# A change to a kernel

A Trainium2 kernel in Tile for eight cores. Each change is traced through the code before it is run; then its result is given, and at the end why.

## The inputs

From the reference program:

~~~python
kernel_name = 'mk_seq_preln_d1_jaxref_r4_b1bb38'
~~~

The reference program's inputs, by name, type and shape, before any split over the cores:

~~~text
L0_attn_q_x: bfloat16 [4, 2048, 256]
L0_attn_ln1_w: bfloat16 [256]
L0_attn_ln1_b: bfloat16 [256]
L0_attn_wq: bfloat16 [256, 256]
L0_attn_bq: bfloat16 [256]
L0_attn_wk: bfloat16 [256, 256]
L0_attn_bk: bfloat16 [256]
L0_attn_wv: bfloat16 [256, 256]
L0_attn_bv: bfloat16 [256]
L0_attn_wo: bfloat16 [256, 256]
L0_attn_bo: bfloat16 [256]
L0_attn_ln2_w: bfloat16 [256]
L0_attn_ln2_b: bfloat16 [256]
L0_attn_fc_w: bfloat16 [256, 1024]
L0_attn_fc_b: bfloat16 [1024]
L0_attn_proj_w: bfloat16 [1024, 256]
L0_attn_proj_b: bfloat16 [256]
L0_ffn_gate_w: bfloat16 [8, 256]
L0_ffn_gate_b: bfloat16 [8]
L0_ffn_expert_w: bfloat16 [8, 256, 256]
L0_ffn_expert_b: bfloat16 [8, 256]
~~~

## The kernel

This version passes the check below.

~~~python
import numpy as np
import concourse.bass as bass
from concourse import mybir
BF = mybir.dt.bfloat16
F32 = mybir.dt.float32
U32 = mybir.dt.uint32
ALU = mybir.AluOpType
ACTF = mybir.ActivationFunctionType
AX = mybir.AxisListType
PE = mybir.EngineType.PE
NB = 4
NR = 8
TOK = 256
EPS = 1e-5
BIG = float(2.0 ** 120)
def input_shard_spec():
    return {"L0_attn_q_x": (None, ("core_a", "core_b", "hbm"), None)}
def _pattern():
    pat = np.zeros((128, 2, 8), np.float32)
    for p in range(128):
        b = p % 32 - 16
        if 0 <= b < 8:
            pat[p, 1, b] = 1.0
            pat[p, 0, :] = -BIG
            pat[p, 0, b] = 0.0
    return pat
def kernel(tc, ins, outs):
    nc = tc.nc
    g = {k.replace("L0_", ""): v for k, v in ins.items()}
    x_d = g["attn_q_x"]
    out_d = outs[0]
    V, S, P, T = nc.vector, nc.scalar, nc.gpsimd, nc.tensor
    ident_d = nc.inline_tensor(np.eye(128, dtype=np.float32), name="ident_c")
    pat_d = nc.inline_tensor(_pattern().reshape(128, 16), name="pat_c")
    fT_dram = [nc.dram_tensor(f"fT_s{b}", [4, 128, TOK], BF) for b in range(NB)]
    v_dram = [nc.dram_tensor(f"v_s{b}", [16, 8, 32, 17], BF) for b in range(NB)]
    a_dram = [nc.dram_tensor(f"a_s{b}", [16, 8, 32, 16], BF) for b in range(NB)]
    with (
        tc.sbuf_pool(name="const", bufs=1) as cp,
        tc.sbuf_pool(name="work", bufs=3) as wp,
        tc.sbuf_pool(name="keep", bufs=1) as kp,
        tc.psum_pool(name="ps", bufs=8) as pp,
    ):
        def psum(dt=F32):
            return pp.tile([128, 512 if dt == F32 else 1024], dt, name="ps", tag="ps")
        Y = nc.sync
        xs = [kp.tile([128, 2, 256], BF, name=f"x{b}") for b in range(NB)]
        def load_x(b):
            Y.dma_start(out=xs[b][:], in_=x_d[b, :, :].rearrange("(p t) d -> p t d", t=2))
        identf = cp.tile([128, 128], F32, name="identf")
        pat32 = cp.tile([128, 2, 8], F32, name="pat32")
        wq_s = cp.tile([128, 2, 3, 256], BF, name="wqkv_raw")
        def col(eng, name, k):
            t = cp.tile([128, k], BF, name=name + "_col")
            eng.dma_start(out=t[:], in_=g[name][:].rearrange("(k p) -> p k", p=128))
            return t
        load_x(0)
        S.dma_start(out=pat32[:], in_=pat_d[:, :].rearrange("p (a b) -> p a b", a=2))
        ln1w = col(P, "attn_ln1_w", 2)
        S.dma_start(out=identf[:], in_=ident_d[:, :])
        S.dma_start(out=wq_s[:, :, 0, :], in_=g["attn_wq"][:, :].rearrange("(k p) n -> p k n", p=128))
        load_x(1)
        S.dma_start(out=wq_s[:, :, 1, :], in_=g["attn_wk"][:, :].rearrange("(k p) n -> p k n", p=128))
        ln1b = col(P, "attn_ln1_b", 2)
        Y.dma_start(out=wq_s[:, :, 2, :], in_=g["attn_wv"][:, :].rearrange("(k p) n -> p k n", p=128))
        load_x(2)
        brow = cp.tile([1, 3, 256], BF, name="brow")
        for i, n in enumerate(("bq", "bk", "bv")):
            Y.dma_start(out=brow[:, i, :], in_=g["attn_" + n][:].unsqueeze(0))
        load_x(3)
        pb_bc = cp.tile([128, 256], BF, name="pb_bc")
        P.dma_start(out=pb_bc[:], in_=g["attn_proj_b"][:].partition_broadcast(128))
        wo = cp.tile([128, 2, 256], BF, name="wo")
        Y.dma_start(out=wo[:], in_=g["attn_wo"][:, :].rearrange("(k p) n -> p k n", p=128))
        bo = cp.tile([128, 256], BF, name="bo")
        V.memset(bo[:], 0.0)
        Y.dma_start(out=bo[0:1, :], in_=g["attn_bo"][:].unsqueeze(0))
        ln2w = col(P, "attn_ln2_w", 2)
        ln2b = col(P, "attn_ln2_b", 2)
        fcb = col(P, "attn_fc_b", 8)
        fc_raw = cp.tile([128, 2, 1024], BF, name="fc_raw")
        Y.dma_start(out=fc_raw[:], in_=g["attn_fc_w"][:, :].rearrange("(k p) n -> p k n", p=128))
        pj = cp.tile([128, 8, 256], BF, name="pj")
        ew = cp.tile([128, 8, 2, 256], BF, name="ew_raw")
        gw = cp.tile([8, 256], BF, name="gw")
        gb = cp.tile([1, 8], BF, name="gb")
        eb = cp.tile([128, 8, 256], BF, name="eb")
        P.memset(eb[:], 0.0)
        def late_loads():
            Y.dma_start(out=pj[:], in_=g["attn_proj_w"][:, :].rearrange("(k p) n -> p k n", p=128))
            Y.dma_start(out=gw[:], in_=g["ffn_gate_w"][:, :])
            Y.dma_start(out=gb[:], in_=g["ffn_gate_b"][:].unsqueeze(0))
            Y.dma_start(out=eb[0:1], in_=g["ffn_expert_b"][:, :].unsqueeze(0))
            Y.dma_start(out=ew[:], in_=g["ffn_expert_w"][:, :, :].rearrange("e (k p) d -> p e k d", p=128))
        ones_row = cp.tile([128, 256], BF, name="ones_row")
        V.memset(ones_row[:], 0.0)
        V.memset(ones_row[0:1, :], 1.0)
        ones32 = cp.tile([1, 128], F32, name="ones32")
        V.memset(ones32[:], 1.0)
        neg1 = cp.tile([128, 1], F32, name="neg1")
        V.memset(neg1[:], -1.0)
        expo = cp.tile([128, 4], F32, name="expo")
        V.memset(expo[:, 0:2], -0.5)
        V.memset(expo[:, 2:4], 0.5)
        pat = cp.tile([128, 2, 8], BF, name="pat")
        V.tensor_copy(out=pat[:], in_=pat32[:])
        ident = cp.tile([128, 128], BF, name="ident")
        V.tensor_copy(out=ident[:], in_=identf[:])
        ln1w32 = cp.tile([128, 2], F32, name="ln1w32")
        V.tensor_copy(out=ln1w32[:], in_=ln1w[:])
        QK = [kp.tile([128, 2, 16, 64], BF, name=f"QK{b}") for b in range(NB)]
        vs = [kp.tile([128, 16, 2, 17], BF, name=f"v{b}") for b in range(NB)]
        def fill_pattern(b, eng):
            for i in range(2):
                eng.tensor_copy(
                    out=QK[b][:, i, :, :].rearrange("p h (n a) -> p h n a", n=8),
                    in_=pat[:, i, :].unsqueeze(1).unsqueeze(3).to_broadcast([128, 16, 8, 8]),
                )
            eng.memset(vs[b][:, :, :, 16:17], 1.0)
        wqkv = cp.tile([128, 2, 3, 256], BF, name="wqkv")
        brow2 = cp.tile([128, 3, 256], BF, name="brow2")
        V.memset(brow2[:], 0.0)
        def scale_w(i):
            for k in range(2):
                if i < 1:
                    V.tensor_scalar(out=wqkv[:, k, i], in0=wq_s[:, k, i], scalar1=ln1w32[:, k : k + 1], scalar2=None, op0=ALU.mult)
                else:
                    S.activation(out=wqkv[:, k, i], in_=wq_s[:, k, i], func=ACTF.Copy, scale=ln1w32[:, k : k + 1])
        def brows():
            for i in range(3):
                ps = psum()
                T.matmul(ps[0:1, 0:256], lhsT=ln1b[:, 0:1], rhs=wq_s[:, 0, i, :], start=True, stop=False)
                T.matmul(ps[0:1, 0:256], lhsT=ln1b[:, 1:2], rhs=wq_s[:, 1, i, :], start=False, stop=True)
                V.scalar_tensor_tensor(
                    out=brow2[0:1, i, :], in0=ps[0:1, 0:256], scalar=1.0 if i < 2 else 0.0, in1=brow[:, i, :],
                    op0=ALU.add, op1=ALU.add)
        fcw = cp.tile([128, 2, 1024], BF, name="fcw")
        fcb2 = cp.tile([128, 8], F32, name="fcb2")
        ewT = cp.tile([128, 2, 8, 256], BF, name="ewT")
        gwT = cp.tile([128, 2, 8], F32, name="gwT")
        gb256 = cp.tile([1, 8], F32, name="gb256")
        ln2w32 = cp.tile([128, 2], F32, name="ln2w32")
        def setup_fc():
            V.tensor_copy(out=ln2w32[:], in_=ln2w[:])
            for k in range(2):
                V.tensor_scalar(out=fcw[:, k], in0=fc_raw[:, k], scalar1=ln2w32[:, k : k + 1], scalar2=None, op0=ALU.mult)
            ps = psum()
            for m in range(8):
                for k in range(2):
                    T.matmul(ps[:, m : m + 1], lhsT=fc_raw[:, k, m * 128 : (m + 1) * 128], rhs=ln2b[:, k : k + 1],
                             start=(k == 0), stop=(k == 1))
            V.tensor_tensor(out=fcb2[:], in0=ps[:, 0:8], in1=fcb[:], op=ALU.add)
            ps = psum(BF)
            for k in range(2):
                T.transpose(ps[:, k * 8 : (k + 1) * 8], gw[:, k * 128 : (k + 1) * 128], ident[0:8, 0:8])
            V.tensor_copy(out=gwT[:].rearrange("p k e -> p (k e)"), in_=ps[:, 0:16])
            V.tensor_scalar(out=gb256[:], in0=gb[:], scalar1=float(TOK), scalar2=None, op0=ALU.mult)
        def setup_ew(e2):
            ps = psum(BF)
            pv = ps[:].rearrange("p (e k o) -> p e k o", e=2, k=2)
            for e in range(2):
                for ok in range(2):
                    for dk in range(2):
                        T.transpose(pv[:, e, dk, ok * 128 : (ok + 1) * 128],
                                    ew[:, e2 * 2 + e, ok, dk * 128 : (dk + 1) * 128], ident[:])
            S.copy(out=ewT[:, :, e2 * 2 : e2 * 2 + 2, :].rearrange("p k e o -> p e k o"), in_=pv)
        def stats(src, tag):
            st = wp.tile([128, 2, 6], F32, name="st", tag=tag + "st")
            mv = wp.tile([128, 2, 2], F32, name="mv", tag=tag + "mv", bufs=4)
            for t in range(2):
                V.bn_stats(out=st[:, t, :], in_=src[:, t, :])
            for t in range(2):
                V.bn_aggr(out=mv[:, t, :], in_=st[:, t, :])
            return mv
        def rstd(mv, tag, two=False):
            n = 2 if two else 1
            u = wp.tile([128, n, 2], F32, name="u", tag=tag + "u")
            r = wp.tile([128, n, 2], F32, name="r", tag=tag, bufs=4)
            if two:
                w = wp.tile([128, 2], F32, name="w", tag=tag + "w")
                V.tensor_scalar(out=u[:, 0, :], in0=mv[:, :, 1], scalar1=1.0 + EPS, scalar2=EPS * EPS, op0=ALU.mult, op1=ALU.add)
                V.tensor_scalar(out=w[:], in0=mv[:, :, 1], scalar1=EPS, scalar2=None, op0=ALU.add)
                V.reciprocal(out=w[:], in_=w[:])
                V.tensor_tensor(out=u[:, 1, :], in0=u[:, 0, :], in1=w[:], op=ALU.mult)
            else:
                V.tensor_scalar(out=u[:, 0, :], in0=mv[:, :, 1], scalar1=EPS, scalar2=None, op0=ALU.add)
            P.tensor_tensor(out=r[:], in0=u[:], in1=expo[:, 0 : 2 * n].rearrange("p (a b) -> p a b", b=2), op=ALU.pow)
            return r
        def apply_ln(src, mv, r, z):
            for t in range(2):
                V.tensor_scalar(out=z[:, t, :], in0=src[:, t, :], scalar1=mv[:, t, 0:1], scalar2=r[:, 0, t : t + 1],
                                op0=ALU.subtract, op1=ALU.mult)
        def transp(zz, tag, evac, bufs=3):
            ps = psum(BF)
            pv = ps[:, 0:512].rearrange("p (k c) -> p k c", k=2)
            for t in range(2):
                for k in range(2):
                    T.transpose(pv[:, k, t * 128 : (t + 1) * 128], zz(t, k), ident[:])
            zT = wp.tile([128, 2, 256], BF, name="zT", tag=tag, bufs=bufs)
            evac(zT, pv)
            return zT
        def copyS(o, i):
            S.copy(out=o[:], in_=i)
        def flat(t):
            return t[:].rearrange("p t n -> p (t n)")
        x1s, yTs, gts = [None] * NB, [None] * NB, [None] * NB
        def batch(b):
            mv = stats(xs[b], "a")
            r12 = rstd(mv, "r12", True)
            yield
            if b == 0:
                scale_w(0)
                scale_w(1)
                scale_w(2)
            z = wp.tile([128, 2, 256], BF, name="z", tag="z", bufs=4)
            apply_ln(xs[b], mv, r12, z)
            zT = transp(lambda t, k: z[:, t, k * 128 : (k + 1) * 128], "zT", copyS)
            if b == 0:
                brows()
            yield
            fT = wp.tile([128, 4, 256], BF, name="fT", tag="fT")
            for i in range(2):
                ps = psum()
                for m in range(2):
                    o = ps[:, m * 256 : (m + 1) * 256]
                    for k in range(2):
                        T.matmul(o, lhsT=wqkv[:, k, i, m * 128 : (m + 1) * 128],
                                 rhs=zT[:, k, :].rearrange("p (n j g) -> p j n g", n=8, j=4), start=(k == 0), stop=False)
                    T.matmul(o, lhsT=brow2[:, i, m * 128 : (m + 1) * 128], rhs=ones_row[:, 0:256], start=False, stop=True)
                e = wp.tile([128, 512], BF, name="e", tag="e")
                S.activation(out=e[:], in_=ps[:], func=ACTF.Exp, bias=neg1[:])
                V.scalar_tensor_tensor(out=fT[:, 2 * i : 2 * i + 2, :].rearrange("p m c -> p (m c)"), in0=e[:], scalar=1.0,
                                       in1=ps[:], op0=ALU.min, op1=ALU.max)
                if i == 0:
                    yield
            Y.dma_start(out=fT_dram[b][:, :, :].rearrange("i p c -> p i c"), in_=fT[:])
            yield
            ps = psum()
            for t in range(2):
                o = ps[:, t * 256 : (t + 1) * 256]
                for k in range(2):
                    T.matmul(o, lhsT=zT[:, k, t * 128 : (t + 1) * 128], rhs=wqkv[:, k, 2, :], start=(k == 0), stop=False)
                T.matmul(o, lhsT=ones_row[:, 0:128], rhs=brow2[:, 2, :], start=False, stop=True)
            S.copy(out=vs[b][:, :, :, 0:16].rearrange("p h t e -> p t h e"),
                   in_=ps[:].rearrange("p (t h e) -> p t h e", t=2, h=16))
            Y.dma_start(out=v_dram[b][:].rearrange("h (t n) s e -> (n s) (h t) e", t=2),
                        in_=vs[b][:].rearrange("p h t e -> p (h t) e"))
            yield
            for j in range(4):
                Y.dma_start(
                    out=QK[b][32 * j : 32 * j + 16].rearrange("d i h c -> d (i h) c"),
                    in_=fT_dram[b][:, :, j * 64 : (j + 1) * 64].rearrange("i (h d) c -> d (i h) c", d=16))
            xr = kp.tile([128, 2, 256], BF, name=f"xr{b}")
            P.tensor_tensor(out=xr[:], in0=xs[b][:], in1=pb_bc[:].unsqueeze(1).to_broadcast([128, 2, 256]), op=ALU.add)
            yield
            Vg = wp.tile([128, 32, 17], BF, name="Vg", tag="Vg")
            Y.dma_start(out=Vg[:], in_=v_dram[b][:].rearrange("h n s e -> (h n) s e"))
            yield
            yield
            A = wp.tile([128, 32, 16], BF, name="A", tag="A")
            sms = {}
            def stage1(js, i):
                s_ps = [psum() for j in js]
                for gg in range(4):
                    c0 = i * 4 + gg
                    for j, ps in zip(js, s_ps):
                        T.matmul(ps[:, gg * 128 : (gg + 1) * 128],
                                 lhsT=QK[b][32 * j : 32 * j + 24, 1].rearrange("p h (n a) -> p (h n) a", a=8)[:, :, c0],
                                 rhs=QK[b][32 * j : 32 * j + 24, 0].rearrange("p h (n a) -> p (h n) a", a=8)[:, :, c0], start=True, stop=True,
                                 tile_position=(32 * j, 0))
                for j, ps in zip(js, s_ps):
                    u = j * 2 + i
                    sm = sms[u] = wp.tile([128, 512], BF, name="sm", tag="sm", bufs=6)
                    if j % 2 == 1 and u != 5:
                        V.tensor_scalar(out=sm[:], in0=ps[:], scalar1=0.0, scalar2=None, op0=ALU.max)
                    else:
                        S.activation(out=sm[:], in_=ps[:], func=ACTF.Relu)
            def stage2(u, o_ps):
                for gg in range(4):
                    gi = u * 4 + gg
                    T.matmul(o_ps[:, (gi % 16) * 17 : (gi % 16) * 17 + 17],
                             lhsT=sms[u][:, gg * 128 : (gg + 1) * 128], rhs=Vg[:, gi, :], start=True, stop=True)
            def norm(hf, o_ps):
                ov = o_ps[:, 0 : 16 * 17].rearrange("p (g e) -> p g e", e=17)
                dn = wp.tile([128, 16, 1], F32, name="dn", tag="dn")
                V.tensor_scalar(out=dn[:], in0=ov[:, :, 16:17], scalar1=1e-6, scalar2=None, op0=ALU.add)
                V.reciprocal(out=dn[:], in_=dn[:])
                V.tensor_tensor(out=A[:, hf * 16 : (hf + 1) * 16, :], in0=ov[:, :, 0:16],
                                in1=dn[:].to_broadcast([128, 16, 16]), op=ALU.mult)
            stage1((0, 1), 0)
            yield
            stage1((0, 1), 1)
            o_ps = psum()
            stage2(0, o_ps)
            stage2(2, o_ps)
            yield
            stage1((2, 3), 0)
            stage2(1, o_ps)
            stage2(3, o_ps)
            norm(0, o_ps)
            yield
            stage1((2, 3), 1)
            o_ps = psum()
            stage2(4, o_ps)
            stage2(6, o_ps)
            yield
            stage2(5, o_ps)
            stage2(7, o_ps)
            norm(1, o_ps)
            Y.dma_start(out=a_dram[b][:].rearrange("h n s e -> (h n) s e"), in_=A[:])
            yield
            yield
            at = wp.tile([128, 2, 256], BF, name="at", tag="at")
            for t in range(2):
                Y.dma_start(out=at[:, t, :].rearrange("p (h e) -> p h e", h=16),
                            in_=a_dram[b][:, 4 * t : 4 * t + 4].rearrange("h n s e -> (n s) h e"))
            yield
            yield
            tT = transp(lambda t, k: at[:, t, k * 128 : (k + 1) * 128], "aT", copyS)
            yield
            ps = psum()
            for t in range(2):
                o = ps[:, t * 256 : (t + 1) * 256]
                for k in range(2):
                    T.matmul(o, lhsT=tT[:, k, t * 128 : (t + 1) * 128], rhs=wo[:, k, :], start=(k == 0), stop=False)
                T.matmul(o, lhsT=ones_row[:, 0:128], rhs=bo[:], start=False, stop=True)
            xp = wp.tile([128, 2, 256], BF, name="xp", tag="xp")
            for t in range(2):
                V.scalar_tensor_tensor(out=xp[:, t, :], in0=z[:, t, :], scalar=r12[:, 1, t : t + 1],
                                       in1=ps[:, t * 256 : (t + 1) * 256], op0=ALU.mult, op1=ALU.add)
            mv = stats(xp, "b")
            r = rstd(mv, "r3")
            xs_ = wp.tile([128, 2, 256], BF, name="xs_", tag="xs_")
            P.tensor_tensor(out=xs_[:], in0=xp[:], in1=xr[:], op=ALU.add)
            yield
            hz = wp.tile([128, 2, 256], BF, name="hz", tag="hz")
            apply_ln(xp, mv, r, hz)
            hT = transp(lambda t, k: hz[:, t, k * 128 : (k + 1) * 128], "hT", copyS)
            yield
            gl = wp.tile([128, 8, 256], BF, name="gl", tag="gl")
            for m2 in range(4):
                ps = psum()
                for mm in range(2):
                    m = m2 * 2 + mm
                    for k in range(2):
                        T.matmul(ps[:, mm * 256 : (mm + 1) * 256], lhsT=fcw[:, k, m * 128 : (m + 1) * 128], rhs=hT[:, k, :],
                                 start=(k == 0), stop=(k == 1))
                    S.activation(out=gl[:, m, :], in_=ps[:, mm * 256 : (mm + 1) * 256], func=ACTF.Gelu, bias=fcb2[:, m : m + 1])
                if m2 % 2 == 1:
                    yield
            ps = psum()
            for t in range(2):
                for m in range(8):
                    T.matmul(ps[:, t * 256 : (t + 1) * 256], lhsT=gl[:, m, t * 128 : (t + 1) * 128], rhs=pj[:, m, :],
                             start=(m == 0), stop=(m == 7))
            x1 = x1s[b] = kp.tile([128, 2, 256], BF, name=f"x1_{b}")
            V.tensor_tensor(out=flat(x1), in0=ps[:], in1=flat(xs_), op=ALU.add)
            mv = stats(x1, "c")
            r = rstd(mv, "r4")
            yield
            y = wp.tile([128, 2, 256], BF, name="y", tag="y")
            apply_ln(x1, mv, r, y)
            ys = wp.tile([128, 2], F32, name="ys", tag="ys")
            def evac(o, i):
                for k in range(2):
                    S.activation(out=o[:, k, :], in_=i[:, k, :], func=ACTF.Copy, accum_out=ys[:, k : k + 1])
            yTs[b] = transp(lambda t, k: y[:, t, k * 128 : (k + 1) * 128], "yT", evac, bufs=4)
            yield
            ps = psum()
            for k in range(2):
                T.matmul(ps[0:1, 0:8], lhsT=ys[:, k : k + 1], rhs=gwT[:, k, :], start=(k == 0), stop=(k == 1))
            mine = wp.tile([1, 8], F32, name="mine", tag="mine")
            V.tensor_tensor(out=mine[:], in0=ps[0:1, 0:8], in1=gb256[:], op=ALU.add)
            send_gate(b, mine)
            for _ in range(GATE_SLOTS):
                yield
            ps = psum()
            T.matmul(ps[:, 0:64], lhsT=ones32[:], rhs=every[b][:].rearrange("p r e -> p (r e)"), start=True, stop=True)
            L = wp.tile([128, 8], F32, name="L", tag="L")
            V.tensor_reduce(out=L[:], in_=ps[:, 0:64].rearrange("p (r e) -> p e r", r=8), axis=AX.X, op=ALU.add)
            m8 = wp.tile([128, 8], F32, name="m8", tag="m8")
            V.max(out=m8[:], in_=L[:])
            ix = wp.tile([128, 8], U32, name="ix", tag="ix")
            V.max_index(out=ix[:], in_max=m8[:], in_values=L[:])
            d = wp.tile([128, 1], F32, name="d", tag="d")
            V.tensor_tensor(out=d[:], in0=m8[:, 0:1], in1=m8[:, 1:2], op=ALU.subtract)
            th = wp.tile([128, 1], F32, name="th", tag="th")
            S.activation(out=th[:], in_=d[:], func=ACTF.Tanh, scale=0.5 / 2048.0)
            gt = wp.tile([128, 2], F32, name="gt", tag="gt")
            V.tensor_scalar(out=gt[:, 0:1], in0=th[:], scalar1=0.5, scalar2=0.5, op0=ALU.mult, op1=ALU.add)
            V.tensor_scalar(out=gt[:, 1:2], in0=th[:], scalar1=-0.5, scalar2=0.5, op0=ALU.mult, op1=ALU.add)
            er = [nc.values_load(ix[0:1, r : r + 1], engines=[PE], min_val=0, max_val=7) for r in range(2)]
            yield
            acc = x1
            for r in range(2):
                ps = psum()
                for t in range(2):
                    o = ps[:, t * 256 : (t + 1) * 256]
                    for k in range(2):
                        T.matmul(o, lhsT=yTs[b][:, k, t * 128 : (t + 1) * 128],
                                 rhs=ewT[:, k, bass.ds(er[r], 1), :].rearrange("p e o -> p (e o)"),
                                 start=(k == 0), stop=False)
                    T.matmul(o, lhsT=ones_row[:, 0:128], rhs=eb[:, bass.ds(er[r], 1), :].rearrange("p e o -> p (e o)"),
                             start=False, stop=True)
                G = wp.tile([128, 2, 256], BF, name="G", tag="G")
                S.activation(out=flat(G), in_=ps[:], func=ACTF.Gelu)
                nx = wp.tile([128, 2, 256], BF, name="nx", tag=f"nx{r}")
                V.scalar_tensor_tensor(out=flat(nx), in0=flat(G), scalar=gt[:, r : r + 1], in1=flat(acc),
                                       op0=ALU.mult, op1=ALU.add)
                acc = nx
            send_out(b, acc)
            yield
        GATE_SLOTS = 3
        LAG = 4
        every = [kp.tile([1, 8, 8], F32, name=f"ev{b}") for b in range(NB)]
        recv = [kp.tile([128, 8, 512], BF, name=f"rc{b}") for b in range(NB)]
        extra = {0: [lambda: fill_pattern(0, V)], 3: [lambda: fill_pattern(1, P)], 6: [lambda: fill_pattern(2, P)],
                 9: [lambda: fill_pattern(3, P)], 7: [late_loads], 12: [setup_fc],
                 13: [lambda: setup_ew(0)], 14: [lambda: setup_ew(1)], 15: [lambda: setup_ew(2)], 16: [lambda: setup_ew(3)]}
        ET = mybir.EngineType
        with (
            tc.collective(replica_groups=[list(range(8))], shared_outs=[e[:] for e in every] + [e[:] for e in recv], sems=8) as cc,
            tc.manual_schedule(engines={ET.PE, ET.Activation, ET.DVE, ET.Pool, ET.SP}),
        ):
            def send_gate(b, mine):
                n = cc.remote_dma_broadcast_einops(every[b][:], mine[:], remote_sem=cc.sems[b], repeat="R p e -> S p R e")
                cc.wait_inc(cc.sems[b], n, acquire=[every[b][:]])
            def send_out(b, acc):
                n = cc.remote_dma_broadcast_einops(recv[b][:], flat(acc), remote_sem=cc.sems[4 + b],
                                                   repeat="R p f -> S p R f")
                cc.wait_inc(cc.sems[4 + b], n, acquire=[recv[b][:]])
                Y.dma_start(out=out_d[b, :, :].rearrange("(r p t) d -> p r (t d)", r=8, p=128), in_=recv[b][:])
            gens = [batch(b) for b in range(NB)]
            live = [True] * NB
            slot = 0
            while any(live):
                for b in range(NB):
                    if live[b] and slot >= LAG * b:
                        try:
                            next(gens[b])
                        except StopIteration:
                            live[b] = False
                for f in extra.get(slot, ()):
                    f()
                slot += 1
~~~

## The check

Each version is built for the chip and then run in the instruction-level simulator with its race detector on. The run must end, and the outputs must be finite and agree with the reference within bounds. A version can fail by a data race, a semaphore race, a deadlock, NaN or inf, wrong values, a read of memory that it has not written, or a refusal by the build. The simulator fills memory that was never written with NaN and refuses most reads of bytes that still belong to an earlier tile. Tile gives a tile its slot at its first write; tiles of one tag take their slots in the order in which the code first writes them, while other ready work may be reordered; a deadlock over slots is found when the kernel is built. The race detector takes semaphore waits and drains, with what follows from them, as order. Queue order serves between TensorE's matmuls and transposes, except in the row-tile case below; on another engine it does not order a compute instruction's write after an earlier compute instruction's read, whatever the distance. It also counts as data races, when nothing orders them, two engines on one PSUM bank and 32-partition quadrant, reads included; two matmuls from different row tiles of one tiling mode into one bank and quadrant; and two Pool instructions in which different Q7 cores both read or both write the same 16 partitions, the cores being counted from each operand's start partition. A wait on an engine's compute instruction covers its earlier compute instructions. Most reads of SBUF or PSUM bytes last written under another tensor's name are refused, padding included.

## Change 1, to the kernel above

~~~diff
--- before.py
+++ after.py
@@ -411,7 +411,7 @@
             send_out(b, acc)
             yield
         GATE_SLOTS = 3
-        LAG = 4
+        LAG = 2
         every = [kp.tile([1, 8, 8], F32, name=f"ev{b}") for b in range(NB)]
         recv = [kp.tile([128, 8, 512], BF, name=f"rc{b}") for b in range(NB)]
         extra = {0: [lambda: fill_pattern(0, V)], 3: [lambda: fill_pattern(1, P)], 6: [lambda: fill_pattern(2, P)],
~~~

### Trace

1. The diff has one hunk: `LAG = 4` becomes `LAG = 2`. No shape, bank, semaphore, tag or index is edited. It alters the test `slot >= LAG * b`, so batch b now runs its step s in slot 2b+s instead of 4b+s. This changes program order against `extra` (QK, vs, fcw, ewT) and the overlap of the rotating tags (`sm`, `Vg`, `xs_`, `z`, `zT`, `gl`, `ps` and others).

2. Steps of `batch`, counted by yields: 0 stats; 1 z and zT; 2 and 3 the fT halves, with the fT store in 3; 4 the vs copy and v store; 5 QK loads; 6 Vg; 7 empty; 8 to 12 stages, with the a store in 12; 14 `at`; 16 tT; 17 xp and xs_; 18 hT; 19 and 20 gl; 21 x1; 22 yT; 23 gate; 26 gate read; 27 experts and send_out.

3. Can a pattern fill now land after the data it must precede? `fill_pattern` writes all 128 partitions of QK[b], the rows loaded at step 5 included, and vs column 16, stored at step 4. Batches run before extras within a slot. Fills are at slots 0, 3, 6, 9. Step 4 falls at slots 4, 6, 8, 10 and step 5 at 5, 7, 9, 11. For b=3, fill 9 precedes vs store 10 and QK load 11. For b=2, fill 6 precedes 8 and 9. The margin shrinks to one slot for b=3, but the order holds.

4. Are the other extras still early enough? `late_loads` at 7, `setup_fc` at 12 and `setup_ew` at 13 to 16 precede the first fcw use (batch 0, slot 19), pj (21), gwT (23) and ewT (27). Batch 0 has not moved, and later batches run after it. `scale_w` and `brows` run in batch 0 at slot 1; batch 1 first needs wqkv at slot 4.

5. Could `sm` with `bufs=6` run out and deadlock? Number its tiles in first-write order. Slot 8: t0,t1. Slot 9: t2,t3, then `stage2(0)` and `stage2(2)` free t0,t1. Slot 10, b0: t4,t5, freeing t2,t3; b1: t6,t7. Slot 11, b0: t8,t9 while t4 to t7 are live, which makes six exactly; then t4,t5 are freed. b1 takes t10,t11, again six, and frees t6,t7. Slot 12: b0 frees t8,t9; b1 takes t12,t13 and frees t10,t11; b2 takes t14,t15. Slot 13: b1 takes t16,t17, six live. Every tile n comes after the release of n-6, and the pattern repeats for b3 to slot 18. Full, but never over.

6. `Vg` has 3 buffers and lives over steps 6 to 12: slots 6-12, 8-14, 10-16, 12-18. In slot 12, b0 issues `stage2(5, o_ps)` and `stage2(7, o_ps)` before b3's `Y.dma_start(out=Vg[:]...` because b ascends. Three suffice.

7. `xs_` lives over steps 17 to 21: slots 17-21, 19-23, 21-25, 23-27. At most three are live, and b3 writes at 23 after b0's last read at 21. `z` and `r12` reach step 17, but each has 4 buffers for 4 batches; `yT` likewise has four. `zT` (1-4), `A` (10-12), `at` (14-16), `hT` (18-20), `gl` (19-21) and `gt` (26-27) each overlap at most two batches.

8. PSUM has eight banks on one tag. Only `o_ps` crosses yields. b0's second, slots 11-12, meets b1's first plus two `stage1` tiles: four banks. Between any `o_ps` allocation and its `norm` at most about five other tiles are taken (slots 15-16: 3, then `setup_ew`, then tT). Even strict rotation over eight fits. `stage1` still gives each row tile its own PSUM tile, which satisfies the different-row-tile rule on the Trainium skill's PSUM page, and a reused bank waits for the evacuation.

9. Does the collective order change dangerously? Gates now go at 23, 25, 27, 29 and outputs at 27, 29, 31, 33. Each has its own `cc.sems[b]` or `cc.sems[4 + b]` and its own destination. All cores run the same sequence, and each core's send precedes its wait. The engine carrying `wait_inc` is not printed, but any wait concerns sends earlier in that common order. PE index registers live over slots 26-27, then 28-29, without overlap.

10. DRAM scratch is per batch, and no SBUF total changes. The riskiest new access is b3's QK load and vs store, closed by `9: [lambda: fill_pattern(3, P)]` preceding slots 10 and 11; next comes `sm` at exactly six. No fault was found, so a pass is forecast.

Verdict before the run: it passes the check (chance of passing: 90 in 100).

### Result

The version passed the check.

## Why change 1 passed

A near version read memory that it had not written, or went out of bounds:

~~~text
concourse.bass_interp.WorkerFailure: Worker process crashed during simulation: 1 (exit code 1), 2 (exit code 1), 3 (exit code 1), 4 (exit code 1), 5 (exit code 1), 6 (exit code 1), 7 (exit code 1), 8 (exit code 1)
Worker 1 raised RuntimeError: Attempt to read data for sbuf tensor v2_173 (id: 41) accessed memory that's partially uninitialized
(The other workers' errors are in this exception's `raised`, and on stderr.)
~~~

From that version to this one:

~~~diff
--- before.py
+++ after.py
@@ -412,5 +412,5 @@
             yield
         GATE_SLOTS = 3
-        LAG = 1
+        LAG = 2
         every = [kp.tile([1, 8, 8], F32, name=f"ev{b}") for b in range(NB)]
         recv = [kp.tile([128, 8, 512], BF, name=f"rc{b}") for b in range(NB)]
~~~

The shift lets batch b run step s in slot `LAG * b + s`, while the fills in `extra` keep fixed slots: 0, 3, 6, 9. `fill_pattern` must be issued before the v store, which reads all 17 columns of `vs[b]` at step 4, because only `eng.memset(vs[b][:, :, :, 16:17], 1.0)` writes the seventeenth. It must also precede the QK loads at step 5, or it would overwrite their rows.

With `LAG = 2` the v stores fall in slots 4, 6, 8, 10 and the QK loads in 5, 7, 9, 11. `9: [lambda: fill_pattern(3, P)]` comes one slot before batch 3's store, the tightest margin.

With `LAG = 1` the stores fall in 4, 5, 6, 7. Within a slot the batches run before the extras, so the fill of batch 2 (slot 6) follows its store in that slot, and the fill of batch 3 (slot 9) follows its store in 7. The message names `v2_173`, the tile `v2`, "partially uninitialized": columns 0 to 15 written, column 16 not. The message does not name the reading instruction, but in the printed code only that v store reads `vs[b]`.

The deciding rule comes from the code and the message: program order fixes which write a read of a tile sees, and the simulator refuses most reads of unwritten bytes, this v store's included.

On a chip. No chip run of this version is shown, and a pass in the simulator leaves that open.

The trace in hindsight. The forecast was right. Step 3 decided it: "fill 9 precedes vs store 10 and QK load 11", and fill 6 precedes 8 and 9.

Step 8 holds on a recount. Between b0's second `o_ps` and its `norm` come only b1's two `stage1` tiles and its first `o_ps`, all in slot 11: three. The most is five, after b2's second `o_ps`: b3's three and `setup_ew(2)` in slot 15, then b0's tT in slot 16.

The pass settles the slot and bank doubts of steps 5 to 8 for the build. Step 9 supposed an engine that carries `wait_inc`: by default it executes nothing and holds no engine, and this core's later reads and writes of the `acquire=` buffers wait for the count.

To carry over. When a pipeline lag changes while helper work stays pinned to absolute slots, recompute for each batch the slot of the first read or overlapping load and compare it with the slot of the fill, counting the order within one slot.
